# A change to a kernel

A Trainium2 kernel in raw Bass. Each change is traced through the code before it is run; then its result is given, and at the end why.

## The inputs

The reference program's inputs, by name, type and shape:

~~~text
x: float32 [4, 256, 256]
ctx_2048: float32 [4, 256, 256]
L0_ffn_router_weight: float32 [16, 256]
L0_ffn_router_bias: float32 [16]
L0_ffn_gate_up_proj: float32 [16, 256, 512]
L0_ffn_gate_up_proj_bias: float32 [16, 512]
L0_ffn_down_proj: float32 [16, 256, 256]
L0_ffn_down_proj_bias: float32 [16, 256]
~~~

## The kernel

This version passes the check below. Parts that the changes do not touch are left out, as marked.

~~~python
import math
from contextlib import ExitStack
import concourse.bass as bass
from concourse import mybir
F32 = mybir.dt.float32
F32R = mybir.dt.float32r
BF16 = mybir.dt.bfloat16
F16 = mybir.dt.float16
U32 = mybir.dt.uint32
I32 = mybir.dt.int32
ALU = mybir.AluOpType
ACT = mybir.ActivationFunctionType
AX = mybir.AxisListType
P = 128
# ... lines 15 to 18 left out
TOP_K = 4
WARM_UP = 36
def xattn_moe(nc, x, ctx_in, w_router, b_router, w_gu, b_gu, w_dn, b_dn, score_dram, out):
    B, S, D = x.shape
    E = w_router.shape[0]
    H = 16
    HD = D // H
    PAIRS = H // 2
    T = B * S
    NT = T // P
    TB = S // P
    KD = D // P
    F = w_dn.shape[1]
    FD = F // P
    SC = 1.0 / HD ** 0.5
    ST = 64
    UNITS = 6
    W = KD * 2 * F + FD * D
    NB = T * TOP_K // P + E - 1
    NB_PAD = NB + NB % 2
    XG = 6
    ST_RING, P_RING = 4, 12
    assert (B, TB, KD, FD, E, P * 8) == (4, 2, 2, 2, 16, T)
    y_dram = nc.dram_tensor("y_rows", (T + P, D + E), F32, kind="Internal").ap()
    acc = [nc.dram_tensor(f"acc_rows{j}", (T + P, D), F32, kind="Internal").ap() for j in range(2)]
    with ExitStack() as es:
        def sb(name, shape, dt=F32):
            return es.enter_context(nc.sbuf_tensor(name, shape, dt))
        def sem(name):
            return es.enter_context(nc.semaphore(name))
        ps = es.enter_context(nc.psum_tensor("ps", [P, 8, 512], F32))
        SCORE, WORK, PVB = (0, 1, 2, 3), (4, 5, 6), 7
        ident = sb("ident", [P, P])
# ... lines 52 to 54 left out
        tok_id = sb("tok_id", [P, NT])
        pad_id = sb("pad_id", [P, 1])
        row_i = sb("row_i", [P, 1], I32)
        row_e = sb("row_e", [P, 1], I32)
        row_j = sb("row_j", [P, 1], I32)
        row_0 = sb("row_0", [P, 1])
        row_f = sb("row_f", [P, 1])
        row_thr = sb("row_thr", [P, 1])
        expert_of = sb("expert_of", [P, P], F32R)
        before_b = sb("before_b", [P, P], BF16)
        ones_b = sb("ones_b", [P, P], BF16)
# ... lines 66 to 79 stand in the diff
        y = y_ext[:, :, 0:D]
        stats = sb("stats", [P, NT, 6])
        mv = sb("mv", [P, NT, 2])
        neg_half = sb("neg_half", [P, TB])
        var_eps = sb("var_eps", [P, 2, NT])
        rstd = sb("rstd", [P, 2, NT])
        q_norm = sb("q_norm", [P, 2, TB, D])
        q_t = sb("q_t", [P, 2, PAIRS, S], F32R)
        k_t = sb("k_t", [P, 2, PAIRS, S], F32R)
        v_aug = sb("v_aug", [P, 2, TB, H, 32])
        neg_max = sb("neg_max", [P, 2, TB, 2, 2, 4])
        max_t = stacks[0:PAIRS, 2 * half_st:E * W - 10 * W].rearrange("p (a h s) -> p a h s", a=2, h=2).bitcast(F32R)
        o_t = sb("o_t", [P, 4, S])
        r_den = sb("r_den", [P, TB, H])
        attn = sb("attn", [P, TB, D])
        y_hi = sb("y_hi", [P, KD, 2, S], F32R)
        y_lo = sb("y_lo", [P, KD, 2, S], F32R)
# ... lines 97 to 104 stand in the diff
        idx_f = sb("idx_f", [P, NT, TOP_K])
        logit_d = sb("logit_d", [P, NT, E])
        logit_e = sb("logit_e", [P, NT, E])
        top_s = sb("top_s", [P, NT])
        top_r = sb("top_r", [P, NT])
        onehot = sb("onehot", [P, NT * TOP_K, E])
        picked = sb("picked", [P, NT * TOP_K, E])
        mask = sb("mask", [P, NT, E], BF16)
        mask_rep = sb("mask_rep", [P, NT, E, 8], BF16)
        rank_i = sb("rank_i", [P, NT * TOP_K], I32)
        low_i = sb("low_i", [P, NT * TOP_K], I32)
        high_i = sb("high_i", [P, NT * TOP_K], I32)
        low_f = sb("low_f", [P, NT * TOP_K])
        vblk_f = sb("vblk_f", [P, NT * TOP_K])
        low_hot = stacks[:, 4 * W:4 * W + NT * TOP_K * P // 2].bitcast(F16).rearrange("p (j n) -> p j n", n=P)
        vblk_hot = sb("vblk_hot", [P, NT * TOP_K, P], F16)
# ... lines 121 to 127 left out
        xg = ctx_tok.rearrange("p t d -> p (t d)")[:, 0:XG * (D + E)].rearrange("p (r n) -> p r n", r=XG)
        v_flat = v_aug.rearrange("p a t h c -> p (a t h c)")
        gate = v_flat[:, 0:2 * F].rearrange("p (r f) -> p r f", r=2)
        sig = v_flat[:, 2 * F:4 * F].rearrange("p (r f) -> p r f", r=2)
        up = v_flat[:, 4 * F:6 * F].rearrange("p (r f) -> p r f", r=2)
        glu = v_flat[:, 6 * F:8 * F].rearrange("p (r f) -> p r f", r=2)
        o_flat = o_t.rearrange("p g s -> p (g s)")
        hid = o_flat[:, 0:2 * F].rearrange("p (r f) -> p r f", r=2)
        hid_t = o_flat[:, 2 * F:4 * F].rearrange("p (r k n) -> p r k n", r=2, k=FD)
        x_t = q_norm.rearrange("p a t d -> p (a t d)")[:, 0:3 * D].rearrange("p (r k n) -> p r k n", r=3, k=KD)
        o_sb = x_tok[:, 0:3, :]
        parts = w_all[:, 0:3, :].rearrange("p e n -> p (e n)")[:, 0:2 * NT * D].rearrange("p (s t d) -> p s t d", s=2, t=NT)
        x_in = [sem(f"x_in{b}") for b in range(B)]
        ctx_dma = [sem(f"ctx_in{b}") for b in range(B)]
        small_in = sem("small_in")
        bias_in = sem("bias_in")
# ... lines 144 to 165 left out
        exp_done = sem("exp_done")
        sel_done = sem("sel_done")
        pv_done = sem("pv_done")
        o_evac = sem("o_evac")
        y_ready = sem("y_ready")
        yhi_ready = sem("yhi_ready")
        raw_b_zero = sem("raw_b_zero")
        ffn_consts = sem("ffn_consts")
        tables_ready = sem("tables_ready")
        bias_ready = sem("bias_ready")
# ... lines 176 to 181 stand in the diff
        mask_rep_ready = sem("mask_rep_ready")
        score_ready = sem("score_ready")
        y_out = sem("y_out")
        rank_full = sem("rank_full")
        count_full = sem("count_full")
        vblk_ready = sem("vblk_ready")
        vblk_hot_ready = sem("vblk_hot_ready")
        low_hot_ready = sem("low_hot_ready")
# ... lines 190 to 217 left out
        def slot(b):
# ... lines 219 to 221 left out
            if b + 1 < B:
                new = b + 1
                order = [("T", new, (0, 1, 2)), ("V", old, (4,)), ("T", new, (3, 4, 5)), ("V", old, (5,)),
                         ("S", b, (0,)), ("V", old, (6,)), ("T", new, (6,)), ("V", old, (7,)),
                         ("X", new, (0, 1)), ("S", b, (1,)), ("X", new, (2, 3)), ("S", b, (2,)),
                         ("O", old, (0, 1)), ("X", new, (4, 5)), ("T", new, (7,)), ("S", b, (3, 4)),
                         ("X", new, (6, 7)), ("V", b, (0,)), ("M", new, (0,)), ("X", new, (8, 9)),
                         ("V", b, (1,)), ("X", new, (10, 11)), ("S", b, (5,)), ("V", b, (2, 3)),
                         ("M", new, (1,))]
                if b == 0:
                    order.remove(("T", new, (3, 4, 5)))
                    order[1:1] = [("M", b, (1,)), ("T", new, (3, 4, 5))]
                if b == 2:
                    order.append(("Y", 0, (0,)))
            else:
                order = [("S", b, (0,)), ("V", old, (4, 5, 6, 7)), ("Y", 1, (0,)),
                         ("S", b, (1,)), ("O", old, (0, 1)), ("L", 0, (0,)), ("S", b, (2, 3, 4)),
                         ("V", b, (0,)), ("S", b, (5,)), ("V", b, (1, 2, 3)), ("R", 0, (0,)), ("V", b, (4,)),
                         ("Y", 2, (0,)), ("V", b, (5, 6, 7)), ("O", b, (0, 1))]
            return [u for kind, batch, numbers in order if batch >= 0 for u in of(kind, batch, numbers)]
        first = (("T", (0, 1, 2, 3, 4, 5)), ("X", (0, 1)), ("T", (6,)), ("X", (2, 3)), ("T", (7,)),
                 ("X", (4, 5, 6, 7, 8, 9, 10, 11)), ("M", (0,)))
        steps = [(kind, 0, n) for kind, numbers in first for n in numbers]
        for b in range(B):
            steps += [u for u in slot(b) if u not in steps]
        late = [("L", 1, 0), ("Y", B - 1, 0), ("R", 1, 0), ("L", 2, 0), ("R", 2, 0)]
        PARTS = [(0, NT // 2), (NT // 2, NT - TB), (NT - TB, NT)]
        def t_use(n):
            return (n // 2) % 2, n // 4, n % 2
        def x_use(n):
# ... lines 252 to 255 left out
            return 1, n % 2, 4 * half + 2 * (n // 2), 2, S
# ... lines 257 to 266 left out
        for kind, b, n in uses:
            if kind == "T" and by_act(n):
# ... lines 269 to 278 left out
        bank_of, before = [], []
        last_use = {}
        free, preamble = WORK + SCORE, None
        for u in steps + late:
            if u[0] == "S" and preamble is None:
# ... lines 284 to 303 left out
        def queries_out(eng, b, n):
            t, half, _ = t_use(n)
            u = ("T", b, n)
            eng.wait_ge(work_full, slot_of[u] + 1)
            if b >= 2:
                eng.wait_ge(st_full, 2 * UNITS * (b - 1))
            dst = q_t[:, b % 2, 4 * half:4 * half + 4, t * P:(t + 1) * P]
            src = ps[:, work_bank(u), :].rearrange("p (a q) -> p a q", a=4)
            if by_act(n):
                eng.activation(dst, src, ACT.Copy).then_inc(work_act, 1)
            else:
                eng.tensor_copy(dst, src).then_inc(work_dve, 1)
        def pairs_of(part):
            lo, hi = PARTS[part]
            return range(lo * TOP_K, hi * TOP_K)
        block = es.enter_context(nc.Block())
        @block.sync
        def _(sp):
            def load_weights(e, done):
                sp.dma_start(w_all[:, e, 0:KD * 2 * F].rearrange("p (k n) -> p k n", k=KD),
                             w_gu[e].rearrange("(k p) n -> p k n", p=P)).then_inc(done, 16)
                sp.dma_start(w_all[:, e, KD * 2 * F:W].rearrange("p (k n) -> p k n", k=FD),
                             w_dn[e].rearrange("(k p) n -> p k n", p=P)).then_inc(done, 16)
            for b in range(B):
                sp.dma_start(x_tok[:, TB * b:TB * b + TB, :], x[b].rearrange("(t p) d -> p t d", p=P)
                             ).then_inc(x_in[b], 16)
                if b >= 1:
                    sp.dma_start(ctx_tok[:, TB * b:TB * b + TB, :], ctx_in[b].rearrange("(t p) d -> p t d", p=P)
# ... lines 332 to 337 stand in the diff
                for half in range(2):
                    sp.wait_ge(*emptied[slot_of[("M", b, half)]])
                    for s in range(2):
                        sp.dma_start(q_t[64 * s + 32:64 * s + 33, b % 2, 4 * half:4 * half + 4, :].bitcast(F32),
                                     max_t[4 * s:4 * s + 4, b % 2, half, :].bitcast(F32)
                                     ).then_inc(max_rows[b % 2][half], 16)
                    if b == 0 and half == 1:
# ... lines 345 to 351 stand in the diff
                            sp.wait_ge(small_t, 1)
                        load_weights(e, w_early)
                    if b == B - 1 and half == 0:
                        sp.wait_ge(bias_ready, 1)
                        load_weights(5, w_early)
                    if b == 2 and half == 0:
# ... lines 358 to 365 stand in the diff
            for e in range(10, 14):
                load_weights(e, w_late)
# ... lines 368 to 373 stand in the diff
                sp.wait_ge(y_ready, hi)
                sp.wait_ge(score_ready, part + 1)
                sp.dma_start(y_dram[lo * P:hi * P, :].rearrange("(t p) d -> p t d", p=P),
                             y_ext[:, lo:hi, :]).then_inc(y_out, 16)
            for b in range(B - 1):
                x1_out(b)
            y_rows(0)
            sp.wait_ge(pv_done, 2 * B)
# ... lines 382 to 389 stand in the diff
                load_weights(e, w_last)
            sp.wait_ge(dn_done, NB)
            for s in (1, 0):
                sp.wait_ge(added[s], 16 * ((NB + 1 - s) // 2))
                for j in range(4):
                    sp.dma_start(parts[:, s, 2 * j:2 * j + 2, :],
                                 acc[s][2 * j * P:(2 * j + 2) * P, :].rearrange("(t p) d -> p t d", p=P)
                                 ).then_inc(back[j], 16)
            for j in range(4):
                sp.wait_ge(sum_ready, j + 1)
                sp.dma_start(out[j].rearrange("(t p) d -> p t d", p=P), parts[:, 0, 2 * j:2 * j + 2, :]
                             ).then_inc(out_dma, 16)
            sp.wait_ge(out_dma, 64)
        @block.gpsimd
        def _(pool):
            done = [0]
            def step(ins):
                done[0] += 1
                ins.then_inc(pool_step, 1)
            def settle():
                pool.wait_ge(pool_step, done[0])
            step(pool.memset(ident[:, :], 0.0))
            settle()
            pool.affine_select(out=ident[:, :], in_=ident[:, :], compare_op=ALU.not_equal, fill=1.0, base=0,
                               pattern=[[-1, P]], channel_multiplier=1).then_inc(consts, 1)
            step(pool.memset(neg_half[:, :], -0.5))
            def rsqrt(b, which):
                pool.wait_ge(var_ready, B * which + b + 1)
# ... lines 418 to 427 left out
            def dup(b):
# ... lines 429 to 432 left out
                pool.tensor_scalar(qs[:, :, 48:64], qs[:, :, 0:16].bitcast(F32), 1.0, 1.0, ALU.mult, ALU.mult
                                   ).then_inc(stack_dup, 1)
                pool.tensor_scalar(ks[:, :, 16:32], ks[:, :, 0:16].bitcast(F32), 1.0, 1.0, ALU.mult, ALU.mult
                                   ).then_inc(stack_dup, 1)
            def values(b):
# ... lines 438 to 440 left out
                for t in range(TB):
                    pool.tensor_scalar(v_aug[:, b % 2, t, :, 0:HD],
                                       ctx_tok[:, TB * b + t, :].rearrange("p (h d) -> p h d", h=H),
                                       1.0, 1.0, ALU.mult, ALU.mult).then_inc(v_ready, 1)
            def select(u):
                pool.wait_ge(exp_done, u + 1)
                w, n = (S, 2) if u % UNITS < 4 else (P, 4)
# ... lines 448 to 450 left out
            def ffn_tables():
                pool.iota(iota_c[:, :], pattern=[[1, P]], base=0, channel_multiplier=0,
                          allow_small_or_imprecise_dtypes=True).then_inc(ffn_consts, 1)
                pool.iota(tok_id[:, :], pattern=[[P, NT]], base=1, channel_multiplier=1,
                          allow_small_or_imprecise_dtypes=True).then_inc(ffn_consts, 1)
                pool.iota(pad_id[:, :], pattern=[[0, 1]], base=T + 1, channel_multiplier=1,
# ... lines 457 to 460 left out
                step(pool.memset(sel_e[:, :], 0.0))
            def ffn_selects():
# ... lines 463 to 465 left out
                for row in (0, 32, 64):
                    settle()
                    step(pool.affine_select(out=sel_e[:, :], in_=sel_e[:, :], compare_op=ALU.not_equal,
                                            fill=1.0, base=-row, pattern=[[-1, E]], channel_multiplier=1))
                settle()
                pool.memset(bias_w[:, :], 0.0).then_inc(ffn_consts, 1)
                pool.memset(zeros[:, :], 0.0).then_inc(zero_rows, 1)
            def counted(part):
                lo, hi = PARTS[part]
                pool.wait_ge(mask_ready, part + 1)
                pool.tensor_copy(mask_rep[:, lo:hi, :, :],
                                 mask[:, lo:hi, :].unsqueeze(3).to_broadcast([P, hi - lo, E, 8])
                                 ).then_inc(mask_rep_ready, 1)
# ... lines 479 to 485 stand in the diff
            stack_pads(1)
            rsqrt(0, 0)
            dup(0)
            step(pool.memset(ident_b[:, :], 0.0))
            step(pool.memset(mask_diag[:, :, :], 0.0))
            settle()
            pool.affine_select(out=ident_b[:, :], in_=ident_b[:, :], compare_op=ALU.not_equal, fill=1.0, base=0,
# ... lines 493 to 495 left out
            for b in range(1, B):
# ... lines 497 to 504 left out
            pool.memset(raw_b[:, :], 0.0).then_inc(raw_b_zero, 1)
            ffn_selects()
            values(1)
            for kind, b, n in steps:
                if kind == "S":
                    u = 2 * UNITS * b + 2 * n
                    select(u)
                    select(u + 1)
                    if n == 2 and 2 <= b + 1 < B:
# ... lines 514 to 516 left out
                    if n == 2 and b + 2 < B:
# ... lines 518 to 521 left out
            rsqrt(B - 1, 1)
# ... lines 523 to 527 left out
            def gather(i):
                pool.indirect_dma_start(out=xg[:, i % XG, :], out_offset=None, in_=y_dram[:, :],
                                        in_offset=bass.IndirectOffsetOnAxis(ap=slot_tok[:, i:i + 1], axis=0)
                                        ).then_inc(x_got[i % XG], 16)
            def add_rows(i):
                pool.wait_ge(o_ready, i + 1)
                fwait(pool, added[i % 2], 16 * (i // 2))
                pool.indirect_dma_start(out=acc[i % 2][:, :],
                                        out_offset=bass.IndirectOffsetOnAxis(ap=slot_tok[:, i:i + 1], axis=0),
                                        in_=o_sb[:, i % 3, :], in_offset=None, compute_op=ALU.add
                                        ).then_inc(added[i % 2], 16)
            pool.wait_ge(slot_tok_ready, 1)
# ... lines 540 to 545 stand in the diff
                if i + XG < NB:
                    gather(i + XG)
        @block.scalar
        def _(act):
            act.dma_start(ctx_tok[:, 0:TB, :], ctx_in[0].rearrange("(t p) d -> p t d", p=P)
                          ).then_inc(ctx_dma[0], 16)
            def stack_high(b):
                par = b % 2
                if b >= 2:
                    act.wait_ge(work_full, slot_of[("T", b - 2, 7)] + 1)
# ... lines 556 to 558 left out
                act.activation(ks[:, :, 0:16], ctx_tok[:, TB * b:TB * b + TB, :]
                               .rearrange("p t (h d) -> p (t h) d", h=H), ACT.Copy).then_inc(stack_hi, 1)
                act.wait_ge(q_norm_ready, TB * (b + 1))
                act.activation(qs[:, :, 0:16], q_norm[:, par, :, :]
                               .rearrange("p t (h d) -> p (t h) d", h=H), ACT.Copy).then_inc(stack_hi, 1)
            def keys_out(b, n):
                t, half, _ = t_use(n)
                u = ("T", b, n)
                act.wait_ge(work_full, slot_of[u] + 1)
                if b >= 2:
                    act.wait_ge(st_full, 2 * UNITS * (b - 1))
                src = ps[:, work_bank(u), :].rearrange("p (a q) -> p a q", a=4)
                act.activation(k_t[:, b % 2, 4 * half:4 * half + 4, t * P:(t + 1) * P], src, ACT.Copy
                               ).then_inc(work_act, 1)
            def exp_unit(u):
                act.wait_ge(st_full, u + 1)
                if u >= P_RING:
                    act.wait_ge(pv_done, u // UNITS - 1)
                act.activation(prob[:, u % P_RING, :], ps[:, u % ST_RING, :], ACT.Exp,
                               scale=SC).then_inc(exp_done, 1)
            def output_t(b, s2):
# ... lines 580 to 582 left out
                act.activation(o_t[:, 2 * s2:2 * s2 + 2, :], ps[:, PVB, :].rearrange("p (g q) -> p g q", g=2),
                               ACT.Copy).then_inc(o_evac, 1)
            def tokens_high(b):
# ... lines 586 to 588 left out
                act.activation(y_hi[:, :, b % 2, :],
                               ps[:, work_bank(("Y", b, 0)), :].rearrange("p (k s) -> p k s", k=KD), ACT.Copy
                               ).then_inc(yhi_ready, 1)
            def top_exp(part):
                lo, hi = PARTS[part]
                act.wait_ge(topd_ready, part + 1)
                act.activation(logit_e[:, lo:hi, :], logit_d[:, lo:hi, :], ACT.Exp).then_inc(tope_ready, 1)
            stack_high(0)
            for kind, b, n in steps:
                if kind == "T" and by_act(n) and t_use(n)[2] == 0:
                    queries_out(act, b, n)
                elif kind == "T" and by_act(n):
# ... lines 601 to 603 left out
                elif kind == "S":
                    exp_unit(2 * UNITS * b + 2 * n)
                    exp_unit(2 * UNITS * b + 2 * n + 1)
                    if n == 2 and b + 2 < B:
                        stack_high(b + 2)
                    if n == 5 and b == B - 1:
                        top_exp(0)
                elif kind == "V" and n % 4 == 3:
# ... lines 612 to 622 stand in the diff
                act.activation(x_t[:, i % 3, :, :], ps[:, 2 + i % 2, 0:D].rearrange("p (k n) -> p k n", k=KD),
                               ACT.Copy).then_inc(xt_ready, 1)
            def sigmoid(i):
                act.wait_ge(g_ready, i + 1)
                fwait(act, glu_ready, i - 1)
                act.activation(sig[:, i % 2, :], gate[:, i % 2, :], ACT.Sigmoid, scale=ALPHA).then_inc(sig_ready, 1)
            def h_turned(i):
                act.wait_ge(ht_full, i + 1)
                fwait(act, dn_done, i - 1)
                act.activation(hid_t[:, i % 2, :, :], ps[:, 4 + i % 2, 0:F].rearrange("p (k n) -> p k n", k=FD),
                               ACT.Copy).then_inc(ht_ready, 1)
            def weighted(i):
                if i == 0:
                    act.wait_ge(block_e_ready, 1)
                    act.wait_ge(acc_in, 16 * (2 + B))
# ... lines 638 to 640 left out
                act.activation(o_sb[:, i % 3, :], ps[:, 6 + i % 2, 0:D], ACT.Copy,
                               scale=xg[:, i % XG, bass.ds(e + D, 1)]).then_inc(o_ready, 1)
# ... lines 643 to 654 left out
        def _(dve):
            done = [0]
            def step(ins):
                done[0] += 1
                ins.then_inc(dve_step, 1)
            def settle():
                dve.wait_ge(dve_step, done[0])
            def row_stats(i):
                step(dve.bn_stats(stats[:, i, :], x_tok[:, i, :]))
# ... lines 664 to 670 left out
            def normalise(dst, i, which):
                return dve.tensor_scalar(dst, x_tok[:, i, :], mv[:, i, 0:1], rstd[:, which, i:i + 1],
                                         ALU.subtract, ALU.mult)
            def tokens(b):
                dve.wait_ge(rstd_ready, B + b + 1)
                dve.wait_ge(v_ready, TB * (b + 1))
                for i in range(TB * b, TB * b + TB):
                    normalise(y[:, i, :], i, 1).then_inc(y_ready, 1)
# ... lines 679 to 693 left out
            def max_rows_t(b, half):
# ... lines 695 to 698 left out
                dve.tensor_copy(max_t[:, b % 2, half, :], ps[0:PAIRS, work_bank(u), 0:S]).then_inc(work_dve, 1)
            def attn_out(b):
# ... lines 701 to 709 left out
                for t in range(TB):
                    dve.tensor_tensor(attn[:, t, :].rearrange("p (h d) -> p h d", h=H), banks[t][:, :, 0:HD],
                                      r_den[:, t, :].unsqueeze(2).to_broadcast([P, H, HD]), ALU.mult
                                      ).then_inc(work_dve, 1)
            def x1_rows(b):
                for t in range(TB):
                    i = TB * b + t
                    dve.wait_ge(*emptied[slot_of[("O", b, t)]])
                    dve.tensor_tensor(x_tok[:, i, :], x_tok[:, i, :], attn[:, t, :], ALU.add).then_inc(x1_ready, 1)
# ... lines 719 to 733 left out
            def block_tables():
                dve.wait_ge(ffn_consts, 5)
                step(dve.tensor_copy(iota_h[:, :], iota_c[:, :]))
                step(dve.tensor_scalar(row_j[:, :], row_i[:, :], 7, None, ALU.bitwise_and))
                step(dve.tensor_scalar(row_e[:, :], row_i[:, :], 3, None, ALU.logical_shift_right))
                settle()
                step(dve.tensor_scalar(row_0[:, :], row_j[:, :], 0.0, None, ALU.is_equal))
                step(dve.tensor_copy(row_f[:, :], row_e[:, :]))
                settle()
                dve.tensor_copy(expert_of[:, :], row_f[:, :].to_broadcast([P, P])).then_inc(tables_ready, 1)
# ... lines 744 to 750 stand in the diff
                step(dve.tensor_copy(bias_w[0:32, :], bias_1[0:32, :]))
                step(dve.tensor_tensor(mid_b[:, :], raw_b[:, :], bias_1[:, :], ALU.subtract))
            def bias_low():
                settle()
                step(dve.tensor_copy(bias_1[:, :], mid_b[:, :]))
                settle()
                step(dve.tensor_copy(bias_w[32:64, :], bias_1[32:64, :]))
                dve.tensor_tensor(bias_w[64:96, :], mid_b[64:96, :], bias_1[64:96, :], ALU.subtract
                                  ).then_inc(bias_ready, 1)
            def router_logit(part):
                lo, hi = PARTS[part]
                m = hi - lo
                t = slice(lo, hi)
# ... lines 764 to 768 left out
                step(dve.tensor_tensor(logits[:, t, :], lg[:, :, 0:E],
                                       br_sb[:, :].unsqueeze(1).to_broadcast([P, m, E]), ALU.add))
# ... lines 771 to 774 left out
                for i in range(lo, hi):
                    step(dve.max(top8[:, i, :], logits[:, i, :]))
            def router_top(part):
                lo, hi = PARTS[part]
                m = hi - lo
                t = slice(lo, hi)
                tk = slice(lo * TOP_K, hi * TOP_K)
                settle()
                dve.tensor_tensor(logit_d[:, t, :], logits[:, t, :], top8[:, t, 0:1].to_broadcast([P, m, E]),
                                  ALU.subtract).then_inc(topd_ready, 1)
                for i in range(lo, hi):
                    step(dve.max_index(idx8[:, i, :], top8[:, i, :], logits[:, i, :]))
                settle()
                step(dve.tensor_copy(idx_f[:, t, :], idx8[:, t, 0:TOP_K]))
                settle()
                step(dve.tensor_tensor(onehot[:, tk, :], iota_c[:, 0:E].unsqueeze(1).to_broadcast([P, m * TOP_K, E]),
                                       idx_f[:, t, :].rearrange("p t k -> p (t k)").unsqueeze(2)
                                       .to_broadcast([P, m * TOP_K, E]), ALU.is_equal))
                settle()
                dve.tensor_reduce(mask[:, t, :], onehot[:, tk, :].rearrange("p (t k) e -> p t e k", k=TOP_K),
                                  AX.X, ALU.max).then_inc(mask_ready, 1)
            def router_scores(part):
                lo, hi = PARTS[part]
                m = hi - lo
                t = slice(lo, hi)
                dve.wait_ge(tope_ready, part + 1)
                dve.wait_ge(mask_ready, part + 1)
                step(dve.tensor_tensor(logit_d[:, t, :], logit_e[:, t, :], mask[:, t, :], ALU.mult))
# ... lines 803 to 807 left out
                dve.tensor_tensor(y_ext[:, t, D:D + E], logit_d[:, t, :],
                                  top_r[:, t].unsqueeze(2).to_broadcast([P, m, E]), ALU.mult).then_inc(score_ready, 1)
            def places(part):
                lo, hi = PARTS[part]
                m = hi - lo
                t = slice(lo, hi)
                tk = slice(lo * TOP_K, hi * TOP_K)
# ... lines 815 to 818 left out
                dve.tensor_tensor(picked[:, tk, :].rearrange("p (t k) e -> p t k e", k=TOP_K),
                                  onehot[:, tk, :].rearrange("p (t k) e -> p t k e", k=TOP_K),
                                  ranks.unsqueeze(2).to_broadcast([P, m, TOP_K, E]), ALU.mult).then_inc(work_dve, 1)
# ... lines 822 to 824 left out
                step(dve.tensor_scalar(high_i[:, tk], rank_i[:, tk], 7, None, ALU.logical_shift_right))
                step(dve.tensor_scalar(low_i[:, tk], rank_i[:, tk], P - 1, None, ALU.bitwise_and))
                settle()
                dve.scalar_tensor_tensor(vblk_f[:, tk], idx_f[:, t, :].rearrange("p t k -> p (t k)"), 8.0,
                                         high_i[:, tk], ALU.mult, ALU.add).then_inc(vblk_ready, 1)
                step(dve.tensor_copy(low_f[:, tk], low_i[:, tk]))
            def hot_lows(part):
                settle()
# ... lines 833 to 845 stand in the diff
                step(dve.tensor_scalar(live_f[:, :], ps[:, 3, 0:1], row_thr[:, :], None, ALU.is_gt))
                settle()
                dve.tensor_copy(live_b[:, :], live_f[:, :]).then_inc(live_ready, 1)
            def picks():
                dve.wait_ge(place_full, 1)
                settle()
                step(dve.tensor_copy(row_0[:, :], ps[:, 3, 8:9]))
                settle()
                dve.tensor_scalar(pick[:, :], iota_c[:, 0:NB_PAD], row_0[:, :], live_f[:, :], ALU.is_equal, ALU.mult
                                  ).then_inc(pick_ready, 1)
            def slot_tokens():
                dve.wait_ge(slot_full, 1)
                step(dve.tensor_scalar(pad_f[:, :], ps[:, 3, 0:NB_PAD], 0.5, pad_id[:, :], ALU.is_lt, ALU.mult))
# ... lines 859 to 866 left out
            for b in range(1, B):
# ... lines 868 to 873 left out
            for b in range(1, B):
                variance(b, 0)
            for kind, b, n in steps:
                if kind == "T" and t_use(n)[2] == 0:
# ... lines 878 to 901 left out
                elif kind == "S":
                    if n == 2 and b + 2 < B:
# ... lines 904 to 916 left out
            tokens(B - 1)
            router_top(1)
            tokens_low(B - 1)
# ... lines 920 to 931 left out
            def gate_out(i):
                dve.wait_ge(gu_done, i + 1)
                fwait(dve, glu_ready, i - 1)
                dve.tensor_scalar(gate[:, i % 2, :], ps[:, i % 2, 0:2 * F:2], LIMIT, None, ALU.min
                                  ).then_inc(g_ready, 1)
            def up_out(i):
                fwait(dve, h_ready, i - 1)
                dve.tensor_scalar(up[:, i % 2, :], ps[:, i % 2, 1:2 * F:2], LIMIT, -LIMIT, ALU.min, ALU.max
                                  ).then_inc(u_ready, 1)
            def gated(i):
                dve.wait_ge(sig_ready, i + 1)
                fwait(dve, h_ready, i - 1)
                dve.tensor_tensor(glu[:, i % 2, :], gate[:, i % 2, :], sig[:, i % 2, :], ALU.mult
                                  ).then_inc(glu_ready, 1)
            def hidden(i):
# ... lines 947 to 949 left out
                dve.scalar_tensor_tensor(hid[:, i % 2, :], up[:, i % 2, :], 1.0, glu[:, i % 2, :], ALU.add, ALU.mult
# ... lines 951 to 961 left out
        def _(pe):
# ... lines 963 to 967 left out
            def stacks_t(b, n):
# ... lines 969 to 973 left out
                bank = claim(("T", b, n))
                src = (q_stack, k_stack)[which]
                for j in range(4):
                    pair = 4 * half + j
                    tr = pe.transpose(ps[:, bank, j * P:(j + 1) * P],
                                      src[:, b % 2, t, 2 * pair:2 * pair + 2, :].bitcast(F32)
                                      .rearrange("p h c -> p (h c)"), ident[:, :])
                tr.then_inc(work_full, 1)
            def row_scores(b, n):
# ... lines 983 to 986 left out
                if n % 6 == 0:
                    for m in range(4):
                        pe.wait_ge(*emptied[slot_of[("T", b, 4 * (n // 6) + m)]])
                if n == 0:
                    pe.wait_ge(consts, 15)
                for j in range(np_):
                    for s in range(2):
                        rows = slice(64 * s, 64 * s + 64)
                        pe.matmul(ps[:, banks[s], j * keys:(j + 1) * keys],
                                  q_t[rows, b % 2, p0 + j, t * P:(t + 1) * P],
                                  k_t[rows, b % 2, p0 + j, 0:keys], start=(j == 0), stop=True,
                                  skip_group_check=True)
                for s in range(2):
                    diag = ps[:, banks[s], :].rearrange("p (a k) -> p a k", k=keys)[:, :, keys - P:keys]
                    pe.matmul(diag, ident_b[:, :], mask_diag[:, 0:np_, :], start=False, stop=True,
                              skip_group_check=True).then_inc(work_full, 1)
            def maxima_t(b, half):
                bank = claim(("M", b, half))
                pe.wait_ge(*emptied[slot_of[("X", b, 6 * half + 5)]])
                for t in range(TB):
                    tr = pe.transpose(ps[0:PAIRS, bank, t * P:(t + 1) * P],
                                      neg_max[:, b % 2, t, half, :, :].rearrange("p s a -> p (s a)"), ident[:, :])
                tr.then_inc(work_full, 1)
            def scores(b, n):
                if n % 3 == 0:
                    pe.wait_ge(max_rows[b % 2][n // 3], 32 * (b // 2 + 1))
                u = 2 * UNITS * b + 2 * n
                s2, i = n // 3, 2 * (n % 3)
                fwait(pe, exp_done, u + 2 - ST_RING)
# ... lines 1016 to 1019 left out
                w = S - q0
                for j in range(np_):
                    pair = 4 * s2 + p0 + j
                    for s in range(2):
                        rows = slice(64 * s, 64 * s + 64)
                        mm = pe.matmul(ps[:, (u + s) % ST_RING, j * w:(j + 1) * w],
                                       k_t[rows, b % 2, pair, kt * P:(kt + 1) * P],
                                       q_t[rows, b % 2, pair, q0:S], start=True, stop=True)
                        if j == np_ - 1:
                            mm.then_inc(st_full, 1)
            def weigh(b, n):
                g, gg, s2 = n // 2, (n // 2) % 2, n // 4
                sg = 2 * b + s2
                col = (g % 2) * S
                pe.wait_ge(sel_done, UNITS * (sg + 1))
# ... lines 1035 to 1038 left out
                if n % 4 == 0:
                    fwait(pe, o_evac, sg)
                for j in (0, 1) if n % 2 == 0 else (2, 3):
# ... lines 1042 to 1044 left out
                    p0 = prob[:, (sg * UNITS + 2 * gg + s) % P_RING, a * S:(a + 1) * S]
                    p1 = prob[:, (sg * UNITS + 4 + s) % P_RING, (2 * gg + a) * P:(2 * gg + a + 1) * P]
                    pe.matmul(ps[rows, PVB, col:col + S], v_aug[:, b % 2, 0, h, :], p0, start=True, stop=True,
                              skip_group_check=True)
                    mm = pe.matmul(ps[rows, PVB, col + P:col + S], v_aug[:, b % 2, 1, h, :], p1,
                                   start=False, stop=True, skip_group_check=True)
                if n % 4 == 3:
                    mm.then_inc(pv_done, 1)
            def output(b, t):
                bank = claim(("O", b, t))
                pe.wait_ge(o_evac, 2 * (b + 1))
                for g in range(4):
                    tr = pe.transpose(ps[:, bank, g * P:(g + 1) * P], o_t[:, g, t * P:(t + 1) * P], ident[:, :])
                tr.then_inc(work_full, 1)
            def tokens_t(b):
                bank = claim(("Y", b, 0))
                pe.wait_ge(y_ready, TB * (b + 1))
                for k in range(KD):
                    for t in range(TB):
                        tr = pe.transpose(ps[:, bank, (TB * k + t) * P:(TB * k + t + 1) * P],
                                          y[:, TB * b + t, k * P:(k + 1) * P], ident[:, :])
                tr.then_inc(work_full, 1)
            def router_logits(part):
                lo, hi = PARTS[part]
                bank = claim(("L", part, 0))
                pe.wait_ge(*emptied[slot_of[("Y", (hi - 1) // TB, 0)]])
                for i in range(lo, hi):
                    for k in range(KD):
                        for half in (y_hi, y_lo):
                            mm = pe.matmul(ps[:, bank, (i - lo) * 2 * E:(i - lo + 1) * 2 * E],
                                           half[:, k, (i // TB) % 2, (i % TB) * P:(i % TB + 1) * P], wr_t[:, k, :],
                                           start=(k == 0 and half is y_hi), stop=(k == KD - 1 and half is y_lo))
                mm.then_inc(work_full, 1)
            def ranks(part):
                lo, hi = PARTS[part]
# ... lines 1080 to 1083 left out
                mm = pe.matmul(ps[:, bank, 0:(hi - lo) * E], before_b[:, :], mask[:, lo:hi, :].rearrange("p t e -> p (t e)"),
                               start=True, stop=True, skip_group_check=True)
                for t in range(hi - 1):
                    at = max(t + 1, lo)
                    mm = pe.matmul(ps[:, bank, (at - lo) * E:(hi - lo) * E].rearrange("p (t e) -> p t e", e=E), ones_b[:, :],
                                   mask[:, t, :].unsqueeze(1).to_broadcast([P, hi - at, E]),
                                   start=False, stop=True, skip_group_check=True)
                mm.then_inc(work_full, 1)
            def counts():
                pe.wait_ge(mask_rep_ready, len(PARTS))
                pe.wait_ge(exp_done, 2 * UNITS * B)
                for t in range(NT):
                    mm = pe.matmul(ps[:, 3, 0:1], mask_rep[:, t, :, :].rearrange("p e j -> p (e j)"), ones_b[:, 0:1],
                                   start=(t == 0), stop=(t == NT - 1))
                mm.then_inc(count_full, 1)
# ... lines 1099 to 1101 left out
            def slots(part):
                pe.wait_ge(vblk_hot_ready, PARTS[part][1] * TOP_K)
                pe.wait_ge(low_hot_ready, part + 1)
                if part == 0:
                    pe.wait_ge(exp_done, 2 * UNITS * B)
                for j in pairs_of(part):
                    mm = pe.matmul(ps[:, 2, 0:P], vblk_hot[:, j, :], low_hot[:, j, :], start=(j == 0),
                                   stop=(j == NT * TOP_K - 1))
                if part == len(PARTS) - 1:
                    mm.then_inc(slots_full, 1)
            def block_slots():
                pe.wait_ge(pick_ready, 1)
                pe.wait_ge(tables_ready, 1)
                pe.matmul(ps[:, 3, 64:64 + NB_PAD], expert_of[:, :], pick[:, :], start=True, stop=True,
                          skip_group_check=True)
                pe.wait_ge(slots_t_ready, 1)
                pe.matmul(ps[:, 3, 0:NB_PAD], slots_t[:, :], pick[:, :], start=True, stop=True,
                          skip_group_check=True).then_inc(slot_full, 1)
            pe.wait_ge(consts, 1)
            for _ in range(WARM_UP):
                pe.transpose(ps[:, SCORE[0], 0:P], ident[:, :], ident[:, :])
            pe.wait_ge(small_in, 32)
            for k in range(KD):
                tr = pe.transpose(ps[:, 7, k * E:(k + 1) * E], wr_sb[:, k * P:(k + 1) * P], ident[0:E, 0:E])
            tr.then_inc(small_t, 1)
            for kind, b, n in steps:
                if kind == "T":
# ... lines 1129 to 1133 left out
                elif kind == "S":
                    scores(b, n)
                elif kind == "V":
                    weigh(b, n)
                elif kind == "O":
                    output(b, n)
                elif kind == "Y":
                    tokens_t(b)
                elif kind == "L":
# ... lines 1143 to 1149 stand in the diff
            slots(0)
            ranks(2)
            counts()
            places()
# ... lines 1154 to 1159 stand in the diff
                for k in range(KD):
                    tr = pe.transpose(ps[:, 2 + i % 2, k * P:(k + 1) * P], xg[:, i % XG, k * P:(k + 1) * P], ident[:, :])
                tr.then_inc(xt_full, 1)
            def gate_up(i):
                if i == 0:
                    pe.wait_ge(bias_ready, 1)
                    pe.wait_ge(w_early, 6 * 32)
                if i == 6:
                    pe.wait_ge(w_mid, 4 * 32)
                if i == 10:
                    pe.wait_ge(w_late, 4 * 32)
                if i == 14:
                    pe.wait_ge(w_last, 2 * 32)
# ... lines 1173 to 1179 stand in the diff
                    mm = pe.matmul(o, x_t[:, i % 3, k, :],
                                   w_all[:, bass.ds(e, 1), k * 2 * F:(k + 1) * 2 * F].rearrange("p a n -> p (a n)"),
                                   start=False, stop=(k == KD - 1))
                mm.then_inc(gu_done, 1)
            def h_turn(i):
                pe.wait_ge(h_ready, i + 1)
                fwait(pe, ht_ready, i - 1)
                for f in range(FD):
                    tr = pe.transpose(ps[:, 4 + i % 2, f * P:(f + 1) * P], hid[:, i % 2, f * P:(f + 1) * P], ident[:, :])
                tr.then_inc(ht_full, 1)
            def down(i):
# ... lines 1191 to 1204 stand in the diff
            x_turn(1)
            for i in range(NB + 2):
                if i < NB:
                    gate_up(i)
                if i >= 2:
                    down(i - 2)
                if 1 <= i <= NB:
                    h_turn(i - 1)
# ... lines 1213 to 1233 left out
~~~

## The check

Each version is built for the chip and then run in the instruction-level simulator with its race detector on. The run must end, and the outputs must be finite and agree with the reference within bounds. A version can fail by a data race, a semaphore race, a deadlock, NaN or inf, wrong values, a read of memory that it has not written, or a refusal by the build. The simulator fills memory that was never written with NaN and refuses most reads of bytes that still belong to an earlier tile. The race detector takes semaphore waits and drains, with what follows from them, as order. Queue order serves between TensorE's matmuls and transposes, except in the row-tile case below; on another engine it does not order a compute instruction's write after an earlier compute instruction's read, whatever the distance. It also counts as data races, when nothing orders them, two engines on one PSUM bank and 32-partition quadrant, reads included; two matmuls from different row tiles of one tiling mode into one bank and quadrant; and two Pool instructions in which different Q7 cores both read or both write the same 16 partitions, the cores being counted from each operand's start partition. A wait on an engine's compute instruction covers its earlier compute instructions. Most reads of SBUF or PSUM bytes last written under another tensor's name are refused, padding included.

## Change 1, to the kernel above

~~~diff
--- before.py
+++ after.py
@@ -66,14 +66,16 @@
         sel_e = sb("sel_e", [P, E], BF16)
         iota_h = sb("iota_h", [P, P], F16)
         zeros = sb("zeros", [P, D + E])
+        b_down = sb("b_down", [P, D])
+        score_t = sb("score_t", [P, NT // 2, P])
         w_all = sb("w_all", [P, E, W])
         prob = w_all[:, 6:10, :].rearrange("p e (a n) -> p (e a) n", n=512)
         stacks = w_all[:, 10:16, :].rearrange("p e n -> p (e n)")
         half_st = 2 * TB * H * ST
         q_stack = stacks[:, 0:half_st].rearrange("p (a t h c) -> p a t h c", a=2, t=TB, h=H).bitcast(F32R)
         k_stack = stacks[:, half_st:2 * half_st].rearrange("p (a t h c) -> p a t h c", a=2, t=TB, h=H).bitcast(F32R)
-        raw_b = w_all[:, 5, 0:2 * F + D]
-        mid_b = w_all[:, 5, 2 * F + D:2 * (2 * F + D)]
+        raw_b = w_all[:, 5, 0:2 * F]
+        mid_b = w_all[:, 5, 2 * F:4 * F]
         x_tok = sb("x_tok", [P, NT, D])
         ctx_tok = sb("ctx_tok", [P, NT, D])
         y_ext = sb("y_ext", [P, NT, D + E])
@@ -97,8 +99,8 @@
         wr_sb = w_all[0:E, 4, 0:D]
         br_sb = sb("br_sb", [P, E])
         wr_t = sb("wr_t", [P, KD, 2 * E], F32R)
-        bias_w = sb("bias_w", [P, 2 * F + D], BF16)
-        bias_1 = sb("bias_1", [P, 2 * F + D], BF16)
+        bias_w = sb("bias_w", [P, 2 * F], BF16)
+        bias_1 = sb("bias_1", [P, 2 * F], BF16)
         logits = sb("logits", [P, NT, E])
         top8 = sb("top8", [P, NT, 8])
         idx8 = sb("idx8", [P, NT, 8], U32)
@@ -176,6 +178,12 @@
         zero_rows = sem("zero_rows")
         x1_ready = sem("x1_ready")
         acc_in = sem("acc_in")
+        x1_out_done = [sem(f"x1_out{b}") for b in range(B)]
+        b_down_in = sem("b_down_in")
+        score_t_full = sem("score_t_full")
+        score_t_ready = sem("score_t_ready")
+        b_rows_full = sem("b_rows_full")
+        b_rows_ready = sem("b_rows_ready")
         topd_ready = sem("topd_ready")
         tope_ready = sem("tope_ready")
         mask_ready = sem("mask_ready")
@@ -332,6 +340,7 @@
                                  ).then_inc(ctx_dma[b], 16)
             sp.dma_start(wr_sb[:, :], w_router[:, :]).then_inc(small_in, 16)
             sp.dma_start(br_sb[:, :], b_router.partition_broadcast(P)).then_inc(small_in, 16)
+            sp.dma_start(b_down[0:E, :], b_dn[:, :]).then_inc(b_down_in, 16)
             load_weights(0, w_early)
             load_weights(1, w_early)
             for b in range(B):
@@ -345,7 +354,6 @@
                         sp.wait_ge(raw_b_zero, 1)
                         for j in range(3):
                             sp.dma_start(raw_b[32 * j:32 * j + E, 0:2 * F], b_gu[:, :]).then_inc(bias_in, 16)
-                            sp.dma_start(raw_b[32 * j:32 * j + E, 2 * F:2 * F + D], b_dn[:, :]).then_inc(bias_in, 16)
                     if 2 * b + half < 3:
                         e = 2 + 2 * b + half
                         if e == 4:
@@ -358,8 +366,7 @@
                         sp.wait_ge(zero_rows, 1)
                         sp.dma_start(y_dram[T:T + P, :], zeros[:, :]).then_inc(y_out, 16)
                         sp.dma_start(acc[0][T:T + P, :], zeros[:, 0:D]).then_inc(acc_in, 16)
-                        sp.dma_start(acc[1].rearrange("(t p) d -> p t d", p=P),
-                                     zeros[:, 0:D].unsqueeze(1).to_broadcast([P, NT + 1, D])).then_inc(acc_in, 16)
+                        sp.dma_start(acc[1][T:T + P, :], zeros[:, 0:D]).then_inc(acc_in, 16)
             sp.wait_ge(work_full, slot_of[("T", B - 1, 7)] + 1)
             for half in range(2):
                 sp.wait_ge(max_rows[1][half], 64)
@@ -368,6 +375,10 @@
             def x1_out(b):
                 sp.wait_ge(x1_ready, TB * (b + 1))
                 sp.dma_start(acc[0][b * S:(b + 1) * S, :].rearrange("(t p) d -> p t d", p=P),
+                             x_tok[:, TB * b:TB * b + TB, :]).then_inc(x1_out_done[b], 16)
+            def b_rows_out(b):
+                sp.wait_ge(b_rows_ready, b + 1)
+                sp.dma_start(acc[1][b * S:(b + 1) * S, :].rearrange("(t p) d -> p t d", p=P),
                              x_tok[:, TB * b:TB * b + TB, :]).then_inc(acc_in, 16)
             def y_rows(part):
                 lo, hi = PARTS[part]
@@ -382,8 +393,12 @@
             for e in range(6, 10):
                 load_weights(e, w_mid)
             x1_out(B - 1)
+            b_rows_out(0)
+            b_rows_out(1)
             y_rows(1)
             y_rows(2)
+            b_rows_out(2)
+            b_rows_out(3)
             sp.wait_ge(slots_full, 1)
             sp.wait_ge(x_got[3], 16)
             for e in range(14, 16):
@@ -479,7 +494,8 @@
             def hot_blocks(part, pairs):
                 pool.wait_ge(vblk_ready, part + 1)
                 for j in pairs:
-                    pool.tensor_scalar(vblk_hot[:, j, :], iota_h[:, :], vblk_f[:, j:j + 1], None, ALU.is_equal
+                    pool.tensor_scalar(vblk_hot[:, j, :], iota_h[:, :], vblk_f[:, j:j + 1],
+                                       tok_id[:, j // TOP_K:j // TOP_K + 1], ALU.is_equal, ALU.mult
                                        ).then_inc(vblk_hot_ready, 1)
             stack_pads(0)
             ffn_tables()
@@ -540,6 +556,8 @@
             pool.wait_ge(y_out, 16 * (1 + len(PARTS)))
             for i in range(XG):
                 gather(i)
+            for b in range(B):
+                pool.wait_ge(x1_out_done[b], 16)
             pool.wait_ge(acc_in, 16 * (2 + B))
             for i in range(NB):
                 add_rows(i)
@@ -612,11 +630,31 @@
                     output_t(b, n // 4)
                 elif kind == "Y":
                     tokens_high(b)
+            def scores_turned(part):
+                lo, hi = PARTS[part]
+                act.wait_ge(score_t_full, part + 1)
+                if part > 0:
+                    act.wait_ge(b_rows_full, 2)
+                act.activation(score_t[0:E, lo % 4:lo % 4 + hi - lo, :], ps[0:E, PVB, 0:(hi - lo) * P]
+                               .rearrange("p (t n) -> p t n", n=P), ACT.Copy).then_inc(score_t_ready, 1)
+            def b_rows(b):
+                act.wait_ge(b_rows_full, b + 1)
+                act.wait_ge(x1_out_done[b], 16)
+                act.wait_ge(y_ready, TB * (b + 1))
+                act.activation(x_tok[:, TB * b:TB * b + TB, :], ps[:, b % 2, :].rearrange("p (t d) -> p t d", t=TB),
+                               ACT.Copy).then_inc(b_rows_ready, 1)
+            scores_turned(0)
+            b_rows(0)
             tokens_high(B - 1)
+            b_rows(1)
             top_exp(1)
             top_exp(2)
             act.wait_ge(slots_full, 1)
             act.activation(slots_t[:, :], ps[:, 2, 0:P], ACT.Copy).then_inc(slots_t_ready, 1)
+            scores_turned(1)
+            scores_turned(2)
+            b_rows(2)
+            b_rows(3)
             def x_turned(i):
                 act.wait_ge(xt_full, i + 1)
                 fwait(act, gu_done, i - 2)
@@ -744,7 +782,7 @@
                 step(dve.scalar_tensor_tensor(row_thr[:, :], row_j[:, :], float(P), row_0[:, :], ALU.mult,
                                               ALU.subtract))
             def bias_high():
-                dve.wait_ge(bias_in, 96)
+                dve.wait_ge(bias_in, 48)
                 dve.wait_ge(ffn_consts, 7)
                 step(dve.tensor_copy(bias_1[:, :], raw_b[:, :]))
                 settle()
@@ -833,13 +871,13 @@
                 if part == 0:
                     dve.wait_ge(work_full, slot_of[("T", B - 1, 7)] + 1)
                 for j in pairs_of(part):
-                    ins = dve.tensor_scalar(low_hot[:, j, :], iota_h[:, :], low_f[:, j:j + 1],
-                                            tok_id[:, j // TOP_K:j // TOP_K + 1], ALU.is_equal, ALU.mult)
+                    ins = dve.tensor_scalar(low_hot[:, j, :], iota_h[:, :], low_f[:, j:j + 1], None, ALU.is_equal)
                 ins.then_inc(low_hot_ready, 1)
             def hot_highs(part, pairs):
                 dve.wait_ge(vblk_ready, part + 1)
                 for j in pairs:
-                    dve.tensor_scalar(vblk_hot[:, j, :], iota_h[:, :], vblk_f[:, j:j + 1], None, ALU.is_equal
+                    dve.tensor_scalar(vblk_hot[:, j, :], iota_h[:, :], vblk_f[:, j:j + 1],
+                                      tok_id[:, j // TOP_K:j // TOP_K + 1], ALU.is_equal, ALU.mult
                                       ).then_inc(vblk_hot_ready, 1)
             def live_blocks():
                 dve.wait_ge(count_full, 1)
@@ -1143,7 +1181,31 @@
                     router_logits(b)
                 elif kind == "R":
                     ranks(b)
+            def scores_t(part):
+                lo, hi = PARTS[part]
+                pe.wait_ge(score_ready, part + 1)
+                if part == 0:
+                    pe.wait_ge(o_evac, 2 * B)
+                else:
+                    pe.wait_ge(score_t_ready, part)
+                for t in range(lo, hi):
+                    tr = pe.transpose(ps[0:E, PVB, (t - lo) * P:(t - lo + 1) * P], y_ext[:, t, D:D + E], ident[:, :])
+                tr.then_inc(score_t_full, 1)
+            def down_rows(b):
+                pe.wait_ge(score_t_ready, max(b, 1))
+                if b == 0:
+                    pe.wait_ge(b_down_in, 16)
+                    pe.wait_ge(exp_done, 2 * UNITS * B)
+                if b >= 2:
+                    pe.wait_ge(b_rows_ready, b - 1)
+                for t in range(TB):
+                    mm = pe.matmul(ps[:, b % 2, t * D:(t + 1) * D], score_t[0:E, (TB * b + t) % 4, :], b_down[0:E, :],
+                                   start=(t == 0), stop=True, skip_group_check=True)
+                mm.then_inc(b_rows_full, 1)
             router_logits(1)
+            scores_t(0)
+            down_rows(0)
+            down_rows(1)
             tokens_t(B - 1)
             ranks(1)
             router_logits(2)
@@ -1154,6 +1216,10 @@
             slots(1)
             slots(2)
             block_slots()
+            scores_t(1)
+            scores_t(2)
+            down_rows(2)
+            down_rows(3)
             def x_turn(i):
                 pe.wait_ge(x_got[i % XG], 16 * (i // XG + 1))
                 fwait(pe, xt_ready, i - 1)
@@ -1173,7 +1239,7 @@
                 e = pe.value_load(block_e[0:1, i:i + 1], min_val=0, max_val=E - 1)
                 fwait(pe, u_ready, i - 1)
                 o = ps[:, i % 2, :]
-                pe.matmul(o, sel_e[:, bass.ds(e, 1)].to_broadcast([P, P]), bias_w[:, 0:2 * F],
+                pe.matmul(o, sel_e[:, bass.ds(e, 1)].to_broadcast([P, P]), bias_w[:, :],
                           start=True, stop=False)
                 pe.wait_ge(xt_ready, i + 1)
                 for k in range(KD):
@@ -1191,14 +1257,12 @@
                 e = pe.value_load(block_e[0:1, i:i + 1], min_val=0, max_val=E - 1)
                 fwait(pe, o_ready, i - 1)
                 o = ps[:, 6 + i % 2, 0:D]
-                pe.matmul(o, sel_e[:, bass.ds(e, 1)].to_broadcast([P, P]), bias_w[:, 2 * F:2 * F + D],
-                          start=True, stop=False)
                 pe.wait_ge(ht_ready, i + 1)
                 for f in range(FD):
                     at = KD * 2 * F + f * D
                     mm = pe.matmul(o, hid_t[:, i % 2, f, :],
                                    w_all[:, bass.ds(e, 1), at:at + D].rearrange("p a n -> p (a n)"),
-                                   start=False, stop=(f == FD - 1))
+                                   start=(f == 0), stop=(f == FD - 1))
                 mm.then_inc(dn_done, 1)
             pe.wait_ge(block_e_ready, 1)
             x_turn(0)
~~~

### Trace

1. Hunks in order, with F = D = 256, E = 16, W = 1536, NB = 47.
 - Buffers: new `b_down` [P,256] and `score_t` [P,4,128]. `raw_b` and `mid_b` shrink to 512 columns, `bias_w` and `bias_1` to 512 bf16.
 - Semaphores: `x1_out_done[4]`, `b_down_in`, `score_t_full`, `score_t_ready`, `b_rows_full`, `b_rows_ready`.
 - SP: `b_dn` goes to `b_down`. The b_dn copies into `raw_b` go. Only the tail of `acc[1]` is zeroed. `x1_out` now signals `x1_out_done[b]`. `b_rows_out(b)` writes `acc[1]` from `x_tok` and signals `acc_in`.
 - Pool: `vblk_hot` is multiplied by `tok_id`, and there are waits on `x1_out_done`.
 - ACT: `scores_turned` (bank 7 to `score_t`) and `b_rows` (banks 0 and 1 to `x_tok`), interleaved with the tail.
 - DVE: `bias_in` 96 becomes 48; `tok_id` moves from `low_hot` to `vblk_hot`.
 - PE: `scores_t` (bank 7), `down_rows` (banks 0 and 1), the gate bias operand now written `bias_w[:, :]`, the bias matmul dropped from `down`.

2. Space. Growth is 1024 + 2048 − 2·512 = 2048 bytes. The large printed tensors are `w_all` 98304, `x_tok` 8192, `ctx_tok` 8192, `y_ext` 8704, `q_norm` 4096, `q_t` and `k_t` 32768, `v_aug` 8192, `o_t` 4096, `attn` 2048, `y_hi` and `y_lo` 8192, `onehot` and `picked` 4096, `mask_rep` 2048, `vblk_hot` 8192: 205312. The other printed tensors before the change (`ident` 512, `expert_of` 512, `before_b` and `ones_b` 512, `iota_h` 256, `zeros` 1088, the two biases 3072, router tables and small columns about 4200 in all) add up with them to about 207.4 kB. The declarations in lines 52 to 54 and 121 to 127 are left out; the names used suggest about 3.1 kB (`ident_b`, `mask_diag`, `iota_c`, `slots_t`, `pick` and others). The total is then about 212.5 kB against about 208 KiB on the Trainium skill's SBUF page. This is tight, apparently within by a few hundred bytes, and the unseen lines keep it from being exact.

3. Bias counts. Three DMAs of 16 give `bias_in` 48, which matches the wait. `bias_w[:, :]` is 512 wide and one bank holds 512 fp32, so the gate matmul fits. In `down`, `start=(f == 0)` now opens the group; `pe.wait_ge(ht_ready, i + 1)` still precedes it and `fwait(pe, o_ready, i - 1)` still frees the bank. Closed.

4. Token ids. One factor of each product carries the id, before and after. Ids reach 1024, exact in F16. Is `tok_id` complete for Pool, which now reads it? The iotas in `ffn_tables` come before later `step` instructions, and `ffn_selects` waits with `settle()`; a wait on a compute instruction covers earlier compute instructions. Closed.

5. `score_t` reuse. PARTS are (0,4), (4,6), (6,8). `scores_turned(0)` fills slots 0 to 3. Part 1 fills 0 and 1, part 2 fills 2 and 3, both after `act.wait_ge(b_rows_full, 2)`, so `down_rows(0)` and `(1)` have read the old ones. `down_rows(2)` reads tokens 4 and 5 after `score_t_ready` 2; `down_rows(3)` reads 6 and 7 after 3. In bank 7, `scores_t(1)` waits `score_t_ready` 1 and `scores_t(2)` waits 2, so each earlier evacuation is over; part 0 waits `o_evac` 8. Closed.

6. Matmul form. `score_t[0:E]` and `b_down[0:E]` both start at partition 0, K = 16, fp32. The second output half has `start=False` after the first cleared the whole bank's bits, so it overwrites, as the Trainium skill's PSUM page gives for disjoint columns. `b_down_in` 16 covers the operand. Closed.

7. `x_tok` as staging. `b_rows(b)` waits `x1_out_done[b]` and `y_ready` 2(b+1), so both the DMA and `normalise` have read the rows. `o_sb` overlays rows 0 to 2; `weighted(0)` waits `acc_in` 96, which is two tails plus four `b_rows_out`. Pool waits that count and the four `x1_out_done` before `add_rows`. Closed.

8. Is there a cycle? ACT `b_rows(0)` needs `x1_out_done[0]`, issued by SP before `y_rows(0)`. PE gives `b_rows_full` 1 and 2 before `tokens_t(B - 1)`, which feeds `tokens_high(B - 1)`. ACT gives `slots_t_ready` before `scores_turned(1)`, as `block_slots` needs. SP issues `y_rows(2)` before `b_rows_out(2)`, so the first six gathers do not wait on `b_rows_out(2)` or `b_rows_out(3)`. No cycle appears.

9. Banks 0 and 1. `down_rows(0)` waits `exp_done` 48, so all ACT reads of the score units are over. `down_rows(2)` needs `b_rows_ready` 1 for bank 0; `down_rows(3)` needs 2 for bank 1. Those close. What follows on the same banks is `gate_up`, whose output is `o = ps[:, i % 2, :]`. For i = 0 that is bank 0, which ACT reads in `b_rows(2)` through `ps[:, b % 2, :]`. Does PE wait for that read, that is for `b_rows_ready` 3 or something later on ACT?

10. PE's waits after `down_rows(3)`, in order: `block_e_ready` 1; in `x_turn(0)` and `x_turn(1)`, `x_got[0]` and `x_got[1]` at 16, with `fwait(pe, xt_ready, i - 1)` at −1 and 0; then in `gate_up(0)`, `bias_ready`, `w_early` 192 and `fwait(pe, u_ready, -1)`. The body of `fwait` is left out; even if it issued these, a threshold of 0 or below requires no increment. Then comes `pe.matmul(o, sel_e[...], bias_w[:, :], start=True, stop=False)`. `pe.wait_ge(xt_ready, i + 1)` stands after that matmul.

11. Could one of those waits imply `b_rows(2)` through another engine? `x_got` comes from `gather`, which follows `slot_tok_ready` and `y_out` 64; `y_out` comes from `zero_rows` and `y_rows(0..2)`, all issued before `b_rows_out(2)`. `slot_tok_ready` descends from `slot_full`, set by `block_slots` on PE before `scores_t(1)`. The printed Pool waits for `x1_out_done` and `acc_in` stand after the first six gathers. `block_e_ready` belongs to the block tables; its setter is left out, but the printed table chain comes from counts and places, which need no bias rows. `bias_ready` and `w_early` are far earlier. The last `b_rows_ready` value PE waits for is 2, which means `b_rows(1)`.

12. So the first bias matmul of `gate_up(0)` writes all 128 partitions of bank 0 while ACT's `b_rows(2)` copy out of bank 0 is unordered with it. The engines run separately, and the Trainium skill's PSUM page calls two engines on one bank and quadrant at once a collision. Before the change bank 0's last ACT reader was an `exp_unit`, and the `exp_done` wait in `counts` and `slots` covered it.

13. Bank 1: `gate_up(1)` follows `xt_ready` 1, met by `x_turned(0)`, which ACT issues after `b_rows(3)`; a wait on an engine's compute instruction covers its earlier compute instructions. Bank 7: `down(1)` comes after ACT's later work. These close, so only the i = 0 write is exposed.

14. Weighing. The missing order on bank 0 does not depend on timing, since a detector working from waits finds none between `b_rows(2)` and the first `gate_up` matmul. The space total is a smaller doubt. A data race, a PSUM bank conflict among its forms, is the forecast.

Verdict before the run: it fails with a data race (chance of passing: 7 in 100).

### Result

The version failed with a data race.

~~~text
PsumBankConflict: PSUM bank conflict (core 0): PE WRITE(ps) and the earlier Activation READ(ps) both use PSUM bank 0, partitions 0-31, and nothing orders them: the earlier instruction is Activation instruction #99 and engine PE is only synchronized with Activation instructions through #98.
Prior Instruction I-1071 : ACT Activation wait:S[y_ready]>=6 out=[dt.float32@x_tok_set+1024:[[2048, 128], [1, 512]]] in=[dt.float32@ps_set:[[4096, 128], [1, 512]], 0, 1, 0] func=ActivationFunctionType.Copy  update:S[b_rows_ready]++1
Current Instruction I-4506 :  PE Matmult out=[dt.float32@ps_set:[[4096, 128], [1, 512]]] in=[dt.bfloat16@bias_w_set:[[512, 128], [1, 512]], dt.bfloat16@sel_e_set:R[PE_tmp_4504][[16, 128], [0, 128]]] start_tensor_calc=True stop_tensor_calc=False tile_size=(128, 128) tile_position=(0, 0) 
~~~

## Trying a fix

Steps 9 to 12 found it. Activation #99, waiting `y_ready` 6, is `b_rows(2)` on bank 0; #98 is `scores_turned(2)`, known through `score_t_ready` 3. PE's I-4506 is the `bias_w` matmul of `gate_up(0)`. That matmul needs a wait on `b_rows_ready`.

~~~diff
--- before.py
+++ after.py
@@ -1231,4 +1231,5 @@
                     pe.wait_ge(bias_ready, 1)
                     pe.wait_ge(w_early, 6 * 32)
+                    pe.wait_ge(b_rows_ready, B)
                 if i == 6:
                     pe.wait_ge(w_mid, 4 * 32)
~~~

Count 4 comes from `b_rows(3)`, so both bank reads precede the first gate matmul. No cycle arises: the last two bias copies need only earlier PE products, `x1_out_done` and `y_ready`, and ACT issues them before `x_turned(0)`. Banks 2, 3 and 7 look ordered, and `acc_in` totals 96. The build got past the space doubt. Left are numerics and a race hidden in the expert loop. Chance of passing: 88 in 100.

The patched version passed the check.

The run confirms that the missing order was the only fault the check still met, though the patched version was not run on a chip. The patch cures the fault. Count 3 would close bank 0; `B` also holds the first bias matmul for `b_rows(3)`, so that copy can no longer overlap it. The change itself stays whole. No other printed place needs mending.

## Why change 1 failed

The deciding rule, in the check and in the Trainium skill's PSUM page, is that two engines may not use one bank and quadrant unordered. Before the change, the `exp_done` waits in `counts` and `slots` covered the last printed ACT reader of bank 0, `exp_unit`. By that page a chip is exposed too: an overlap raises `PSUM_COLLISION` and can spoil the read. A matmul that ran before the read would overwrite the bias rows.

The trace in hindsight. Steps 9 to 12 decided it, naming the exact pair. Step 2 is false where its listed tensors give "205312": the listed sizes add to 197120. Its later "207.4 kB" fits the smaller sum, not the printed one. The first result settles the space doubt, since the version was built and ran. Step 2 rested on left-out declarations, step 11 on the unseen setter of `block_e_ready`, and step 12's account of the former bank 0 readers on left-out bank allocation. The message supports step 11, and the patched version's pass bears out the closings of steps 3 to 8, as far as the check reaches. The pass does not test the closing of bank 1 in step 13, because the added wait for `B` orders `b_rows(3)` too; that closing rests on the printed `xt_ready` wait in `gate_up(0)`.

To carry over. When a change reuses PSUM banks between two phases, check that the first writer of the later phase is ordered after the last access by another engine in the earlier phase to the same bank and quadrant, and that this order already holds at the group's first matmul, not only after it.
